# A change to a kernel

A Trainium2 kernel in raw Bass. Each change is traced through the code before it is run; then its result is given, and at the end why.

## The inputs

From the reference program:

~~~python
kernel_name = 'mk_prb_d1_jaxref_r8_0bf9f9'
~~~

The reference program's inputs, by name, type and shape:

~~~text
L0_attn_hidden_states: float32 [2, 1024, 512]
L0_attn_W_in: float32 [2048, 512]
L0_attn_conv_w: float32 [1024, 4]
L0_attn_conv_b: float32 [1024]
L0_attn_Wx: float32 [64, 1024]
L0_attn_dt_ln_w: float32 [32]
L0_attn_b_ln_w: float32 [16]
L0_attn_c_ln_w: float32 [16]
L0_attn_Wdt: float32 [1024, 32]
L0_attn_dt_bias: float32 [1024]
L0_attn_A: float32 [1024, 16]
L0_attn_D_param: float32 [1024]
L0_attn_W_out: float32 [512, 1024]
L0_ffn_qweight_gu: uint32 [64, 2752]
L0_ffn_qzeros_gu: uint32 [4, 344]
L0_ffn_scales_gu: float32 [4, 2752]
L0_ffn_g_idx_gu: int32 [512]
L0_ffn_qweight_down: uint32 [172, 512]
L0_ffn_qzeros_down: uint32 [10, 64]
L0_ffn_scales_down: float32 [10, 512]
L0_ffn_g_idx_down: int32 [1376]
~~~

## The kernel

This version passes the check below. Parts that the changes do not touch are left out, as marked.

~~~python
from contextlib import ExitStack
import concourse.bass as bass
from concourse import mybir
ALU = mybir.AluOpType
ACT = mybir.ActivationFunctionType
F32 = mybir.dt.float32
F32R = mybir.dt.float32r
U32 = mybir.dt.uint32
I32 = mybir.dt.int32
P = 128
T = 512
HID = 512
KT = HID // P
D = 1024
NC = D // P
N = 16
R = 32
XP = R + 2 * N
TAPS = 4
HALO = TAPS - 1
F = 1376
NF = -(-F // P)
# ... lines 23 to 27 left out
PAIR = 2
SPC = N // PAIR
STEPS = NC * SPC
FIRST = 0
NA, NBR = 4, 3
NDA, NHB = 4, 4
NGATE = 4
NCV = 3
# ... lines 36 to 52 stand in the diff
def at(steps, s):
# ... lines 54 to 91 stand in the diff
UNIT |= {("g", j): 3 * NC + 2 * j for j in range(NF)}
UNIT |= {("up", j): 3 * NC + 2 * j + 1 for j in range(NF)}
UNIT |= {("down", j): 3 * NC + 2 * NF + j for j in range(NF)}
UNITS = len(UNIT)
# ... lines 96 to 98 left out
def build(nc, x, W_in, conv_w, conv_b, Wx, dt_ln_w, b_ln_w, c_ln_w, Wdt, dt_bias, A, D_param, W_out,
          qw_gu, qz_gu, sc_gu, idx_gu, qw_d, qz_d, sc_d, idx_d, consts, out):
    tokens = x.shape[0] * x.shape[1]
# ... lines 102 to 108 stand in the diff
    with ctx:
        def sb(name, shape, dt=F32):
# ... lines 111 to 118 left out
        ring_a = sb("ring_a", [P, NA, 2, T], F32R)
        ring_b = sb("ring_b", [P, NBR, 2, T], F32R)
# ... lines 121 to 125 left out
        gate = sb("gate", [P, NGATE, T])
        ffn_e = sb("ffn_e", [P, T])
        ffn_g = sb("ffn_g", [P, T])
        ffn_u = sb("ffn_u", [P, T])
        h_hl = sb("h_hl", [P, 2, T], F32R)
# ... lines 131 to 150 left out
        shift = sb("shift", [P, 1], U32)
# ... lines 152 to 162 left out
        ps = ctx.enter_context(nc.psum_tensor("ps", [P, 8, T], F32))
        acc = ps[:, 0:4, :]
        PB = [ps[:, 4, :], ps[:, 5, :]]
# ... lines 166 to 175 left out
        stored = [sem(f"stored{k}") for k in range(4)]
        a_full = [sem(f"a_full{k}") for k in range(NA)]
        b_full = [sem(f"b_full{k}") for k in range(NBR)]
        wx_done = sem("wx_done")
        p_full = sem("p_full"); p_read = [sem("p_read0"), sem("p_read1")]
# ... lines 181 to 184 left out
        bc_stored = sem("bc_stored")
# ... lines 186 to 188 left out
        gate_ready = sem("gate_ready")
        h_ready = sem("h_ready"); hh_ready = sem("hh_ready"); hl_ready = sem("hl_ready")
        down_done = sem("down_done")
# ... lines 192 to 196 left out
        tok_full = [sem("tok_full0"), sem("tok_full1")]
        res_done = sem("res_done"); out_evac = sem("out_evac")
        tok_out = [sem("tok_out0"), sem("tok_out1")]
# ... lines 200 to 202 left out
        def chunk_no(i, c):
            return NC * i + (NC + c + 1)
        def added_no(i, s):
            return sum(PREADD) * i + sum(PREADD[k] if k >= 0 else 0 for k in range(s + 1)) if s >= 0 else (
                sum(PREADD) * i - sum(PREADD[k] for k in range(STEPS + s + 1, STEPS)))
        def limit(base, m):
            return cst[:, base:base + 1] if m is FIRST else cst[:, bass.ds(m + base, 1)]
# ... lines 210 to 238 stand in the diff
        wout_nat = bc_all[:, WORDS:WORDS + HID // P * D].rearrange("p (f d) -> p f d", f=HID // P)
        dword_tiles = [u, wout_nat[:, 0:HID // P, 0:HID]]
        dwords = [dword_tiles[j // NC][:, j % NC, :].bitcast(U32) for j in range(NF)]
# ... lines 242 to 260 left out
        STAGES = len(stage)
# ... lines 262 to 264 left out
        res_tile, out_tile = [conv[:, 2, :], e_cg[:]], [conv[:, 0, :], conv[:, 1, :]]
        DEQ = 3 * NC
        def unit_view(tile, n):
            kind, k = KIND[n]
            if kind in ("g", "up") and width(k) < P:
                return tile.rearrange("p a (k f) -> p a k f", k=KT)[:, :, :, 0:width(k)]
            if kind == "down":
                return tile[0:width(k)]
# ... lines 273 to 291 stand in the diff
                for tile, lo, hi in ((dword_tiles[0], 0, NC), (dword_tiles[1], NC, full)):
                    sp.dma_start(tile[r:P:8, 0:hi - lo, :].bitcast(U32),
                                 qw_d[P // 8 * lo:P // 8 * hi, :].rearrange("(j w) f -> w j f", w=P // 8)
# ... lines 295 to 303 stand in the diff
        @block.sync
        def _(sp):
            def load_x(m, block_no):
                for t in range(KT):
                    sp.dma_start(lnx[t], x_tok[block_no, t]).then_inc(ln_full, 16)
# ... lines 309 to 314 left out
            for n in range(UNITS):
                if n == NC:
# ... lines 317 to 319 left out
                    for r in range(8):
                        sp.dma_start(words[r:P:8, :, :],
                                     qw_gu.rearrange("(k w) f -> w k f", k=KT)).then_inc(words_full, 16)
                if n == DEQ + 1:
                    sp.wait_ge(prep_mm, DEQ)
                    load_down_words(sp)
                sp.wait_ge(prep_lo, n + 1)
# ... lines 327 to 380 stand in the diff
                for k, (a, b) in enumerate(((0, 0), (0, 1), (1, 0))):
                    last = nc.tensor.matmul(psum, stat(a), mov(b), start=start and k == 0, stop=stop and k == 2,
# ... lines 383 to 392 left out
            for n in range(UNITS):
# ... lines 394 to 409 left out
                for f in range(KT):
# ... lines 411 to 415 left out
                    elif kind in ("g", "up"):
                        col = (kind == "up") * F + k * P
                        rows = pick[:, f * P:(f + 1) * P]
# ... lines 419 to 422 left out
                if kind == "down":
                    rows = dpick[:, k * P:k * P + w]
                    nc.tensor.matmul(ps[0:w, n % 4, :], rows, dsc_parts, start=True, stop=True)
                    last = nc.tensor.matmul(ps[0:w, 4 + n % 4, :], rows, dz_rows, start=True, stop=True)
                last.then_inc(prep_mm, 1)
            pe.wait_ge(prep_lo, UNITS)
# ... lines 429 to 442 stand in the diff
                                  lambda b: xT[:, b, f, :], f == 0, f == KT - 1)
                last.then_inc(p_full, 1)
            def into_acc(ring, slot, rows, hl, last_of_block, done):
                for t in range(KT):
                    last = parts3(acc[:, t, :], lambda a: hl[0:rows, a, t * P:(t + 1) * P],
                                  lambda b: ring[0:rows, slot, b, :], False, last_of_block)
                last.then_inc(done, 1)
            def transposes(i, t):
                kind = ("xt", t)
                bank, _, _ = psum_use(i, kind)
                psum_free(pe, i, kind)
                for f in range(KT):
                    last = nc.tensor.transpose(PB[bank][:, f * P:(f + 1) * P], lnx[t][:, f * P:(f + 1) * P], ident)
                last.then_inc(p_full, 1)
            def x_project(m, c):
# ... lines 458 to 464 left out
            def mean_squares(i, m):
                bank, _, _ = psum_use(i, ("ms", 0))
                psum_free(pe, i, ("ms", 0))
                pe.wait_ge(sq_ready, m + 1)
                nc.tensor.matmul(PB[bank], mean_m[0:XP, :], sp_l[0:XP, 0, :], start=True, stop=True,
                                 skip_group_check=True).then_inc(p_full, 1)
            def delta_rows(i, c, m):
                bank, _, _ = psum_use(i, ("dtz", c))
                psum_free(pe, i, ("dtz", c))
                if m is not None:
# ... lines 475 to 493 stand in the diff
                    pe.wait_ge(pair_added, added_no(i, s))
                else:
                    pe.wait_ge(p_done, step_no(i, s))
                if g == 0:
                    pe.wait_ge(y_added, chunk_no(i, c - 1))
                pairs = 1 if PREADD[s] else PAIR
                for k in range(pairs):
# ... lines 501 to 516 stand in the diff
                for t in at(RES_STEP, s):
                    if t == 0:
                        pe.wait_ge(out_evac, KT * i + KT)
                    pe.wait_ge(tok_full[t % 2], 16 * (2 * i + (t // 2 + 1)))
# ... lines 521 to 551 stand in the diff
                for s in range(HEAD, STEPS):
                    step(i, s)
# ... lines 554 to 556 left out
        def _(act):
            links = [0, 0, 0]
            def link(ins, i):
                links[i is not None] += 1
                ins.then_inc(act_link, 1)
                n = links[i is not None]
                act.wait_ge(act_link, n if i is None else ACT_LINKS * i + (links[0] + n))
# ... lines 564 to 604 left out
            def x_high(i, t):
                bank, full, _ = psum_use(i, ("xt", t))
                act.wait_ge(p_full, full)
                nc.scalar.copy(xT[:, 0, :, t * P:(t + 1) * P],
                               PB[bank].rearrange("p (k t) -> p k t", k=KT)).then_inc(xh_ready, 1)
# ... lines 610 to 617 left out
            def u_tanh(m, c):
                act.wait_ge(cv_ready, NC * m + (c + 1))
                if m is not FIRST or c >= 1:
                    act.wait_ge(u_ready, NC * m + c)
                nc.scalar.activation(e_cg[:], conv[:, c % NCV, :], ACT.Tanh).then_inc(ue_ready, 1)
            def squares(m):
                act.wait_ge(wx_done, m + 1)
                if m is not FIRST:
                    act.wait_ge(delta_ready, NC // 2 * m)
                nc.scalar.activation(sp_l[0:XP, 0, :], M[0:XP, :], ACT.Square).then_inc(sq_ready, 1)
            def root_mean(i, m):
                bank, full, _ = psum_use(i, ("ms", 0))
                act.wait_ge(p_full, full)
                nc.scalar.activation(sp_l[0:XP, 0, :], PB[bank][0:XP, :], ACT.Sqrt,
                                     bias=eps_rms[0:XP, :]).then_inc(p_read[bank], 1)
            def store_bc(m):
                act.wait_ge(xdn_ready, m + 1)
                act.dma_start(bc_dram, xdn[R:XP, :]).then_inc(bc_stored, 16)
            def softplus(i, q, pairs, chunks):
# ... lines 637 to 645 left out
                for c in (2 * q, 2 * q + 1):
                    bank, _, read = psum_use(i, ("dtz", c))
# ... lines 648 to 650 left out
            def skip(i, c):
                act.wait_ge(yl_ready, chunk_no(i, c - 2))
                act.wait_ge(u_ready, NC * i + (c + 1))
                nc.scalar.activation(ud[:, c % 2, :], u[:, c % NC, :], ACT.Copy,
                                     scale=dpar[:, c % NC:c % NC + 1]).then_inc(ud_ready, 1)
            def y_high(i, c):
# ... lines 657 to 676 stand in the diff
                              ).then_inc(full[g], 16)
            def rows(i, g):
                act.wait_ge(dbu_done, step_no(i, g - SPC))
                broadcast(i, 0, B_bc, g, bb_full)
                act.wait_ge(p_done, step_no(i, g - SPC))
                broadcast(i, N, C_bc, g, cb_full)
            def rows_leave(i, ts):
                for t in ts:
                    if t == 0:
                        act.wait_ge(u_ready, NC * i + NC)
                        act.wait_ge(wout_done, chunk_no(i, -1))
                    if t >= 2:
                        act.wait_ge(tok_out[t % 2], 32 * i)
# ... lines 690 to 695 stand in the diff
                    rows(i, s + 2)
                if g == 0:
                    act.wait_ge(delta_ready, NC // 2 * i + (c // 2 + 1))
                act.wait_ge(nsum_done, step_no(i, s - NDA))
                for k in range(PAIR):
                    last = nc.scalar.activation(dA[:, s % NDA, k, :], delta[:, c % 4, :], ACT.Exp,
                                                scale=A_sb[:, c, g * PAIR + k:g * PAIR + k + 1])
# ... lines 703 to 732 stand in the diff
                    y_high(i, c - 1)
                if not first:
# ... lines 735 to 760 stand in the diff
            with act.Fori(0, BLOCKS) as i:
                links[1] = 0
# ... lines 763 to 772 left out
        def _(pool):
# ... lines 774 to 780 left out
            for n in range(DEQ, UNITS):
                pool.wait_ge(prep_hi, n + 1)
                nc.gpsimd.tensor_tensor(unit_view(stage[n % STAGES][:, 1:2, :], n),
                                        unit_view(w_deq[n % 2].rearrange("p (a t) -> p a t", a=1), n),
                                        unit_view(stage[n % STAGES][:, 0:1, :], n).bitcast(F32),
                                        ALU.subtract).then_inc(prep_lo, 1)
            pool.sem_inc(dbu_done, STEPS)
            pool.sem_inc(yl_ready, NC)
            def y_low(i, c):
# ... lines 790 to 795 stand in the diff
                    nc.gpsimd.tensor_tensor(dA[:, s % NDA, 0, :], dA[:, s % NDA, 0, :], dA[:, s % NDA, 1, :],
                                            ALU.add).then_inc(pair_added, 1)
            def step(i, s, first=False):
# ... lines 799 to 804 left out
                nc.gpsimd.tensor_tensor(hb[:, s % NHB, :, :], B_bc[:, g * PAIR:(g + 1) * PAIR, :],
                                        du[:, c % 2, :].unsqueeze(1).broadcast_to([P, PAIR, T]),
# ... lines 807 to 821 stand in the diff
                for s in range(HEAD, STEPS):
                    step(i, s)
# ... lines 824 to 826 left out
        def _(dve):
            links = [0, 0]
            def link(ins, i=None):
                links[i is not None] += 1
                ins.then_inc(vec_link, 1)
                n = links[i is not None]
                dve.wait_ge(vec_link, n if i is None else VEC_LINKS * i + (links[0] + n))
# ... lines 834 to 916 left out
            dve.sem_inc(scan_done, STEPS)
            dve.sem_inc(p_done, STEPS)
            dve.sem_inc(y_added, NC)
            dve.sem_inc(y_gated, NC)
# ... lines 921 to 927 stand in the diff
                                        xT[:, 0, :, t * P:(t + 1) * P].bitcast(F32), ALU.subtract
                                        ).then_inc(p_read[bank], 1)
                if t == KT - 1:
                    for b in range(2):
                        _, _, read = psum_use(i, ("xt", KT - 2 + b))
                        dve.wait_ge(p_read[psum_use(i, ("xt", KT - 2 + b))[0]], read)
                    dve.sem_inc(xt_ready, KT)
            def taps(i, m, c):
                bank, _, read = psum_use(i, ("u", c))
# ... lines 937 to 941 left out
                for k in range(TAPS - 1):
                    ins = nc.vector.scalar_tensor_tensor(conv[:, c % NCV, :], u_raw[:, c % NCV, k:k + T],
# ... lines 944 to 947 left out
            def u_silu(i, m, c):
                dve.wait_ge(ue_ready, NC * m + (c + 1))
                if m is not FIRST:
                    dve.wait_ge(ud_ready, NC * m + (c + 1))
                nc.vector.scalar_tensor_tensor(u[:, c, :], e_cg[:], 1.0, conv[:, c % NCV, :], ALU.add,
                                               ALU.mult).then_inc(u_ready, 1)
            def norm_rows(i, m):
                bank, _, read = psum_use(i, ("ms", 0))
# ... lines 956 to 961 left out
            def delta_pair(pairs, q=0):
                dve.wait_ge(sp_ready, pairs + 1)
                z = delta[:, q % 2 * 2:q % 2 * 2 + 2, :]
                nc.vector.scalar_tensor_tensor(z, z, 0.0, sp_l[:], ALU.max, ALU.add).then_inc(delta_ready, 1)
            def du_rows(c, chunks, pairs):
                if chunks is not FIRST:
                    dve.wait_ge(dbu_done, SPC * chunks + (STEPS - SPC))
                dve.wait_ge(delta_ready, pairs + 1)
# ... lines 970 to 985 stand in the diff
                n = c * N + g * PAIR
                return nc.vector.tensor_copy(carry[:, n:n + PAIR], hb[:, s % NHB, :, T - 1])
            def times_c(i, s):
                c, g = divmod(s, SPC)
                if c == 0:
# ... lines 991 to 996 stand in the diff
                dve.wait_ge(gate_ready, chunk_no(i, c))
                nc.vector.tensor_tensor(ud[:, c % 2, :], Y, ud[:, c % 2, :], ALU.add).then_inc(y_added, 1)
                dve.wait_ge(y_added, chunk_no(i, c))
                nc.vector.tensor_tensor(ud[:, c % 2, :], ud[:, c % 2, :], gate[:, c % NGATE, :],
                                        ALU.mult).then_inc(y_gated, 1)
            def step(i, s, first=False):
                loop = None if first else loop_block[0]
# ... lines 1004 to 1012 left out
                before = not first or s >= 1
                for k in range(PAIR):
# ... lines 1015 to 1019 left out
                    last = nc.vector.tensor_tensor_scan(hb[:, s % NHB, k, :], dA[:, s % NDA, k, :],
                                                        hb[:, s % NHB, k, :], carry[:, n:n + 1],
                                                        ALU.mult, ALU.add)
                last.then_inc(scan_done, 1)
# ... lines 1024 to 1062 stand in the diff
                links[1] = 0
                loop_block[0] = i
# ... lines 1065 to 1076 left out
    per = length // T
# ... lines 1078 to 1086 left out
def kernel(**inputs):
# ... lines 1088 to 1092 left out
    for name in _INS:
        a = np.ascontiguousarray(inputs[name])
        arrays[name] = a
        args.append(nc.dram_tensor(name, a.shape, mybir.dt.from_np(a.dtype), kind="ExternalInput").ap())
    shape = arrays[_INS[0]].shape
    arrays["consts"] = constants(shape[0], shape[1])
    args.append(nc.dram_tensor("consts", arrays["consts"].shape, F32, kind="ExternalInput").ap())
    args.append(nc.dram_tensor("out", shape, F32, kind="ExternalOutput").ap())
# ... lines 1101 to 1103 left out
~~~

## The check

Each version is built for the chip and then run in the instruction-level simulator with its race detector on. The run must end, and the outputs must be finite and agree with the reference within bounds. A version can fail by a data race, a semaphore race, a deadlock, NaN or inf, wrong values, a read of memory that it has not written, or a refusal by the build. The simulator fills memory that was never written with NaN and refuses most reads of bytes that still belong to an earlier tile.

## Change 1, to the kernel above

~~~diff
--- before.py
+++ after.py
@@ -36,17 +36,20 @@
 HEAD = 8
 POOL_LAG = 3
 SUM_LAG = 3
-FFN_STEP = [0] + [6 + (29 * j) // 9 for j in range(NF - 1)]
-DOWN_STEP = [8] + [s + 4 for s in FFN_STEP[1:]]
-GATE_STEP = [5 * c + 1 for c in range(NC)]
-DTZ_STEP = [2 * SPC * q - 5 for q in range(1, NC // 2)]
+G_STEP = [-6, 0] + [9 + (26 * j) // 8 for j in range(NF - 2)]
+UP_STEP = [s + 1 for s in G_STEP]
 RES_STEP = [8, 8, 8, 8]
+DOWN_STEP = [8, 11] + [s + 5 for s in G_STEP[2:]]
+HIGH_STEP = [-3, 9] + [s + 2 for s in UP_STEP[2:]]
+GATE_STEP = [-9, -7, -4, 4, 12, 20, 28, 36]
+EARLY = -10
+DTZ_STEP = [12 * q - 2 for q in range(1, NC // 2)]
 LOAD_X_STEP = 9
 LN_STEP = 30
-XT_STEP = [37, 37, 38, 38]
-U_STEP = [40 + (3 * c) // 2 for c in range(NC)]
+XT_STEP = [39, 39, 40, 40]
+U_STEP = [42 + (10 * c) // 7 for c in range(NC)]
 WX_STEP = [s + 5 for s in U_STEP]
-MS_STEP = 57
+MS_STEP = 58
 DTZ0_STEP = 60
 WOUT_STEP = [SPC * (c + 1) + 5 for c in range(NC - 1)] + [5]
 PREADD = [s % 4 != 3 for s in range(STEPS)]
@@ -54,38 +57,33 @@
     return [n for n, x in enumerate(steps) if x == s]
 def width(j):
     return min(P, F - j * P)
-def psum_order():
-    order = []
-    for s in range(STEPS + 1):
-        for j in at(FFN_STEP, s):
-            order += [("g", j), ("up", j)]
-        order += [("gate", c) for c in at(GATE_STEP, s)]
-        for q in at(DTZ_STEP, s):
-            order += [("dtz", 2 * q + 2), ("dtz", 2 * q + 3)]
-        order += [("xt", t) for t in at(XT_STEP, s)]
-        order += [("u", c) for c in at(U_STEP, s)]
-        if s == MS_STEP:
-            order.append(("ms", 0))
-        if s == DTZ0_STEP:
-            order += [("dtz", 0), ("dtz", 1)]
+def block_items(s):
+    return ([("g", j) for j in at(G_STEP, s)] + [("up", j) for j in at(UP_STEP, s)]
+            + [("gate", c) for c in at(GATE_STEP, s)])
+def items(s):
+    order = block_items(s)
+    for q in at(DTZ_STEP, s):
+        order += [("dtz", 2 * q + 2), ("dtz", 2 * q + 3)]
+    order += [("down", j) for j in at(DOWN_STEP, s)]
+    order += [("xt", t) for t in at(XT_STEP, s)]
+    order += [("u", c) for c in at(U_STEP, s)]
+    if s == MS_STEP:
+        order.append(("ms", 0))
+    if s == DTZ0_STEP:
+        order += [("dtz", 0), ("dtz", 1)]
+    order += [("wout", c) for c in at(WOUT_STEP, s)]
+    if s - STEPS >= EARLY:
+        order += block_items(s - STEPS)
     return order
-FIRST_ORDER = [("xt", t) for t in range(KT)] + [("u", c) for c in range(NC)] + [("ms", 0), ("dtz", 0), ("dtz", 1)]
-BLOCK_ORDER = psum_order()
-def ring_a_order():
-    order = []
-    for s in range(STEPS + 1):
-        order += [("gate", c) for c in at(GATE_STEP, s)]
-        order += [("u", c) for c in at(U_STEP, s)]
-        order += [("wout", c) for c in at(WOUT_STEP, s)]
-    return order
-def ring_b_order():
-    order = []
-    for s in range(STEPS + 1):
-        for j in at(FFN_STEP, s):
-            order += [("g", j), ("up", j)]
-        order += [("down", j) for j in at(DOWN_STEP, s)]
-    return order
-RING_A, RING_B = ring_a_order(), ring_b_order()
+ITERATION = [*range(HEAD, STEPS), *range(HEAD)]
+ALL_ITEMS = [x for s in ITERATION for x in items(s)]
+AHEAD = {x for s in range(EARLY, HEAD) for x in block_items(s)} | {("wout", NC - 1)}
+E_ORDER = [x for s in range(EARLY, STEPS) for x in block_items(s) if x[0] != "up"]
+PSUM_ORDER = [x for x in ALL_ITEMS if x[0] not in ("down", "wout")]
+RING_A = [x for x in ALL_ITEMS if x[0] in ("gate", "u", "wout")]
+RING_B = [x for x in ALL_ITEMS if x[0] in ("g", "up", "down")]
+PSUM_PRE = PSUM_ORDER.index(("xt", 0))
+A_PRE, B_PRE = RING_A.index(("u", 0)), RING_B.index(("g", 0))
 UNIT = {("u", c): c for c in range(NC)}
 UNIT |= {("gate", c): NC + c for c in range(NC)}
 UNIT |= {("wout", c): 2 * NC + c for c in range(NC)}
@@ -102,7 +100,7 @@
     BLOCKS = tokens // T
     PER_SEQ = x.shape[1] // T
     assert BLOCKS > 0
-    assert len(RING_A) % NA == 0 and len(RING_B) % NBR == 0 and NC % NA == 0
+    assert len(RING_A) % NA == 0 and len(RING_B) % NBR == 0 and len(set(ALL_ITEMS)) == len(ALL_ITEMS)
     x_tok = x.rearrange("b (k t p) h -> (b k) t p h", p=P, t=T // P)
     out_tok = out.rearrange("b (k t p) h -> (b k) t p h", p=P, t=T // P)
     ctx = ExitStack()
@@ -210,29 +208,34 @@
         def wait(eng, semaphore, count):
             if not (isinstance(count, int) and count <= 0):
                 eng.wait_ge(semaphore, count)
+        def iteration(i, kind):
+            back = kind in AHEAD
+            return (0, -1) if i is None else (i, -back)
+        def psum_at(i, shift, kind):
+            pos = PSUM_ORDER.index(kind)
+            bank, size = pos % 2, len(PSUM_ORDER)
+            per = len(range(bank, size, 2))
+            prologue = len([k for k in range(PSUM_PRE, size) if k % 2 == bank])
+            return (bank, size * i + (size * shift + size - PSUM_PRE + pos + 1),
+                    per * i + (per * shift + prologue + pos // 2 + 1))
         def psum_use(i, kind):
-            order = FIRST_ORDER if i is None else BLOCK_ORDER
-            pos = order.index(kind)
-            bank = pos % 2
-            nth = pos // 2 + 1
-            if i is None:
-                return bank, pos + 1, nth
-            per = (len(BLOCK_ORDER) + 1 - bank) // 2
-            before = (len(FIRST_ORDER) + 1 - bank) // 2
-            return (bank, len(BLOCK_ORDER) * i + (len(FIRST_ORDER) + pos + 1),
-                    per * i + (before + nth))
+            return psum_at(*iteration(i, kind), kind)
         def psum_free(eng, i, kind):
             bank, _, nth = psum_use(i, kind)
             wait(eng, p_read[bank], nth - 1)
-        def a_use(i, kind):
-            if i is None:
-                return kind[1] % NA, kind[1]
-            k = RING_A.index(kind)
-            return k % NA, len(RING_A) * i + (NC + k)
-        def fill_count(i, kind):
-            if i is None:
-                return kind[1] // NA + 1
-            return len(RING_A) // NA * i + (NC // NA + RING_A.index(kind) // NA + 1)
+        def fill(ring, pre, slots, i, shift, kind):
+            pos = ring.index(kind)
+            per = len(ring) // slots
+            prologue = len([k for k in range(pre, len(ring)) if k % slots == pos % slots])
+            return pos % slots, per * i + (per * shift + prologue + pos // slots + 1)
+        def unit_slot(eng, i, kind):
+            if kind in RING_A:
+                slot, times = fill(RING_A, A_PRE, NA, *iteration(i, kind), kind)
+                eng.wait_ge(a_full[slot], 16 * times)
+                return ring_a, slot
+            slot, times = fill(RING_B, B_PRE, NBR, *iteration(i, kind), kind)
+            eng.wait_ge(b_full[slot], 16 * times)
+            return ring_b, slot
         WORDS = 2 * F * KT
         win_tiles = [ssm[:, 0:NC * HID].rearrange("p (r h) -> p r h", r=NC), u]
         words = bc_all[:, 0:WORDS].bitcast(U32).rearrange("p (k f) -> p k f", k=KT)
@@ -273,19 +276,15 @@
             return tile
         def unit_dram(n):
             return unit_view(units[n].rearrange("p (a t) -> p a t", a=2), n)
-        def unit_used(sp, i, kind, back=0):
+        def unit_used(sp, i, shift, kind):
             if kind[0] == "down":
-                wait(sp, down_done, NF * i + (kind[1] + 1 - NF * back))
+                wait(sp, down_done, NF * i + (NF * shift + kind[1] + 1))
             elif kind == ("wout", NC - 1):
-                wait(sp, wout_done, chunk_no(i, -1 - NC * back))
+                wait(sp, wout_done, chunk_no(i, NC * shift + NC - 1))
             elif kind[0] == "wout":
-                wait(sp, wout_done, chunk_no(i, kind[1] - NC * back))
+                wait(sp, wout_done, chunk_no(i, NC * shift + kind[1]))
             else:
-                wait(sp, p_full, len(BLOCK_ORDER) * i + (psum_use(0, kind)[1] - len(BLOCK_ORDER) * back))
-        def ring_b_step(kind):
-            return (DOWN_STEP if kind[0] == "down" else FFN_STEP)[kind[1]]
-        def ring_a_step(kind):
-            return {"gate": GATE_STEP, "u": U_STEP, "wout": WOUT_STEP}[kind[0]][kind[1]]
+                wait(sp, p_full, psum_at(i, shift, kind)[1])
         def load_down_words(sp):
             full = F // P
             for r in range(8):
@@ -295,9 +294,7 @@
                                  ).then_inc(dwords_full, 16)
                 sp.dma_start(dwords[full][r:F - full * P:8, :], qw_d[P // 8 * full:, :]).then_inc(dwords_full, 16)
         def out_project(pe, into_acc, i, c):
-            unit = ("wout", c % NC)
-            slot, _ = a_use(i, unit)
-            pe.wait_ge(a_full[slot], 16 * fill_count(i, unit))
+            _, slot = unit_slot(pe, i, ("wout", c % NC))
             pe.wait_ge(yl_ready, chunk_no(i, c))
             into_acc(ring_a, slot, P, y_hl, c == -1, wout_done)
         block = ctx.enter_context(nc.Block())
@@ -327,54 +324,35 @@
                 sp.dma_start(unit_dram(n), unit_view(stage[n % STAGES].bitcast(F32), n)).then_inc(stored[n % STAGES], 16)
             for k in range(STAGES):
                 sp.wait_ge(stored[k], 16 * len(range(k, UNITS, STAGES)))
-            def load_a(i, kind):
-                slot, use = a_use(i, kind)
-                if i is None:
-                    if use >= NA:
-                        sp.wait_ge(p_full, psum_use(None, ("u", use - NA))[1])
-                else:
-                    k = RING_A.index(kind)
-                    if k >= NA:
-                        unit_used(sp, i, RING_A[k - NA])
-                    elif isinstance(i, int):
-                        sp.wait_ge(p_full, psum_use(None, ("u", NC - NA + k))[1])
-                    else:
-                        unit_used(sp, i, RING_A[k - NA], 1)
-                n = UNIT[kind]
-                sp.dma_start(unit_view(ring_a[:, slot].bitcast(F32), n), unit_dram(n)).then_inc(a_full[slot], 16)
-            def step(i, s):
-                for n, kind in enumerate(RING_B):
-                    if ring_b_step(kind) == s:
-                        if n < NBR:
-                            wait(sp, down_done, NF * i)
-                        else:
-                            unit_used(sp, i, RING_B[n - NBR])
-                        sp.dma_start(unit_view(ring_b[:, n % NBR].bitcast(F32), UNIT[kind]),
-                                     unit_dram(UNIT[kind])).then_inc(b_full[n % NBR], 16)
-                for kind in RING_A:
-                    if ring_a_step(kind) == s:
-                        load_a(i, kind)
-                for t in at(RES_STEP, s):
-                    if t == 0:
-                        sp.wait_ge(u_ready, NC * i + NC)
-                    elif t >= 2:
-                        sp.wait_ge(res_done, KT * i + (t - 1))
-                    sp.dma_start(res_tile[t % 2], x_tok[i, t]).then_inc(tok_full[t % 2], 16)
-                if s == LOAD_X_STEP:
-                    following = sp.snap((i + 1) % BLOCKS)
-                    sp.wait_ge(res_done, KT * i + KT)
-                    sp.wait_ge(tok_out[0], 32 * i + 16)
-                    sp.wait_ge(tok_out[1], 32 * i + 16)
-                    load_x(i + 1, following)
-            for c in range(NC):
-                load_a(None, ("u", c))
-            for s in range(HEAD):
-                step(0, s)
+            def load(i, shift, kind):
+                ring, pre, slots, tile, full = ((RING_A, A_PRE, NA, ring_a, a_full) if kind in RING_A
+                                                else (RING_B, B_PRE, NBR, ring_b, b_full))
+                pos, n = ring.index(kind), UNIT[kind]
+                before = pos - slots
+                if not (shift and before < pre):
+                    unit_used(sp, i, shift - (before < 0), ring[before])
+                sp.dma_start(unit_view(tile[:, pos % slots].bitcast(F32), n), unit_dram(n)).then_inc(
+                    full[pos % slots], 16)
+            for kind in ALL_ITEMS[ALL_ITEMS.index(("u", 0)):]:
+                if kind in UNIT:
+                    load(0, -1, kind)
             with sp.Fori(0, BLOCKS) as i:
-                for s in range(HEAD, STEPS):
-                    step(i, s)
-                for s in range(HEAD):
-                    step(i + 1, s)
+                for s in ITERATION:
+                    for t in at(RES_STEP, s):
+                        if t == 0:
+                            sp.wait_ge(u_ready, NC * i + NC)
+                        elif t >= 2:
+                            sp.wait_ge(res_done, KT * i + (t - 1))
+                        sp.dma_start(res_tile[t % 2], x_tok[i, t]).then_inc(tok_full[t % 2], 16)
+                    if s == LOAD_X_STEP:
+                        following = sp.snap((i + 1) % BLOCKS)
+                        sp.wait_ge(res_done, KT * i + KT)
+                        sp.wait_ge(tok_out[0], 32 * i + 16)
+                        sp.wait_ge(tok_out[1], 32 * i + 16)
+                        load_x(i + 1, following)
+                    for kind in items(s):
+                        if kind in UNIT:
+                            load(i, 0, kind)
         @block.tensor
         def _(pe):
             def parts3(psum, stat, mov, start, stop):
@@ -429,14 +407,7 @@
             pe.sem_inc(nsum_done, STEPS)
             pe.sem_inc(wout_done, NC)
             def project(i, kind, bank, w):
-                ring = ring_b if kind[0] in ("g", "up") else ring_a
-                if ring is ring_a:
-                    slot, _ = a_use(i, kind)
-                    pe.wait_ge(a_full[slot], 16 * fill_count(i, kind))
-                else:
-                    n = RING_B.index(kind)
-                    slot = n % NBR
-                    pe.wait_ge(b_full[slot], 16 * (len(RING_B) // NBR * i + (n // NBR + 1)))
+                ring, slot = unit_slot(pe, i, kind)
                 psum_free(pe, i, kind)
                 for f in range(KT):
                     last = parts3(PB[bank][0:w, :], lambda a: ring[:, slot, a, f * P:f * P + w],
@@ -475,19 +446,6 @@
                     pe.wait_ge(xdn_ready, m + 1)
                 nc.tensor.matmul(PB[bank], WdtT[:, c * P:(c + 1) * P], xdn[:], start=True, stop=True,
                                  skip_group_check=True).then_inc(p_full, 1)
-            for t in range(KT):
-                if t == 0:
-                    pe.wait_ge(ln_norm, 1)
-                transposes(None, t)
-            pe.wait_ge(xt_ready, KT)
-            for c in range(NC):
-                bank, _, _ = psum_use(None, ("u", c))
-                project(None, ("u", c), bank, P)
-            for c in range(NC):
-                x_project(0, c)
-            mean_squares(None, 0)
-            delta_rows(None, 0, 0)
-            delta_rows(None, 1, 0)
             def state_sum(i, s):
                 c, g = divmod(s, SPC)
                 if PREADD[s]:
@@ -501,16 +459,31 @@
                     last = nc.tensor.matmul(Y, ident, dA[:, s % NDA, k, :], start=(g == 0 and k == 0),
                                             stop=(g == SPC - 1 and k == pairs - 1), skip_group_check=True)
                 last.then_inc(nsum_done, 1)
+            def mlp(i, s):
+                for kind in block_items(s):
+                    bank, _, _ = psum_use(i, kind)
+                    project(i, kind, bank, width(kind[1]) if kind[0] in ("g", "up") else P)
+            def front(i, m, s):
+                for t in at(XT_STEP, s):
+                    if t == 0:
+                        pe.wait_ge(ln_norm, m + 1)
+                    transposes(i, t)
+                for c in at(U_STEP, s):
+                    if c == 0:
+                        pe.wait_ge(xt_ready, KT * m + KT)
+                    bank, _, _ = psum_use(i, ("u", c))
+                    project(i, ("u", c), bank, P)
+                for c in at(WX_STEP, s):
+                    x_project(m, c)
+                if s == MS_STEP:
+                    mean_squares(i, m)
+                if s == DTZ0_STEP:
+                    delta_rows(i, 0, m)
+                    delta_rows(i, 1, m)
             def step(i, s, first=False):
                 if not first or s >= SUM_LAG:
                     state_sum(i, s - SUM_LAG)
-                for j in at(FFN_STEP, s):
-                    for kind in (("g", j), ("up", j)):
-                        bank, _, _ = psum_use(i, kind)
-                        project(i, kind, bank, width(j))
-                for c in at(GATE_STEP, s):
-                    bank, _, _ = psum_use(i, ("gate", c))
-                    project(i, ("gate", c), bank, P)
+                mlp(i, s)
                 for q in at(DTZ_STEP, s):
                     delta_rows(i, 2 * q + 2, None)
                     delta_rows(i, 2 * q + 3, None)
@@ -521,31 +494,22 @@
                     nc.tensor.matmul(acc[:, t, :], ident, res_tile[t % 2], start=True, stop=False,
                                      skip_group_check=True).then_inc(res_done, 1)
                 for j in at(DOWN_STEP, s):
-                    n = RING_B.index(("down", j))
-                    pe.wait_ge(b_full[n % NBR], 16 * (len(RING_B) // NBR * i + (n // NBR + 1)))
+                    _, slot = unit_slot(pe, i, ("down", j))
                     pe.wait_ge(hl_ready, NF * i + (j + 1))
-                    into_acc(ring_b, n % NBR, width(j), h_hl, False, down_done)
-                for t in at(XT_STEP, s):
-                    if t == 0:
-                        pe.wait_ge(ln_norm, i + 2)
-                    transposes(i, t)
-                for c in at(U_STEP, s):
-                    if c == 0:
-                        pe.wait_ge(xt_ready, KT * i + 2 * KT)
-                    bank, _, _ = psum_use(i, ("u", c))
-                    project(i, ("u", c), bank, P)
-                for c in at(WX_STEP, s):
-                    x_project(i + 1, c)
-                if s == MS_STEP:
-                    mean_squares(i, i + 1)
-                if s == DTZ0_STEP:
-                    delta_rows(i, 0, i + 1)
-                    delta_rows(i, 1, i + 1)
+                    into_acc(ring_b, slot, width(j), h_hl, False, down_done)
+                if s >= HEAD:
+                    front(i, i + 1, s)
                 for c in at(WOUT_STEP, s):
                     if c < NC - 1:
                         out_project(pe, into_acc, i, c)
                     elif not first:
                         out_project(pe, into_acc, i, -1)
+                if s - STEPS >= EARLY:
+                    mlp(i + 1, s - STEPS)
+            for s in range(XT_STEP[0], STEPS):
+                front(None, FIRST, s)
+                if s - STEPS >= EARLY:
+                    mlp(0, s - STEPS)
             for s in range(HEAD):
                 step(0, s, True)
             with pe.Fori(0, BLOCKS) as i:
@@ -657,20 +621,6 @@
                 act.wait_ge(y_gated, chunk_no(i, c))
                 act.wait_ge(wout_done, chunk_no(i, c - 1))
                 nc.scalar.copy(y_hl[:, 0, :], ud[:, c % 2, :]).then_inc(yh_ready, 1)
-            for k in range(STAGES):
-                act.wait_ge(stored[k], 16 * len(range(k, UNITS, STAGES)))
-            for t in range(KT):
-                x_high(None, t)
-            for c in range(NC + 1):
-                if c < NC:
-                    u_evacuate(None, FIRST, c)
-                if c >= 1:
-                    u_tanh(FIRST, c - 1)
-            squares(FIRST)
-            root_mean(None, FIRST)
-            store_bc(FIRST)
-            softplus(None, 0, 0, 0)
-            skip(0, 0)
             def broadcast(i, rows, tile, g, full):
                 act.dma_start(tile[:, g * PAIR:(g + 1) * PAIR, :],
                               bc_dram[rows + g * PAIR:rows + (g + 1) * PAIR, :].partition_broadcast(P)
@@ -690,6 +640,57 @@
                     nc.scalar.copy(out_tile[t % 2], acc[:, t, :]).then_inc(out_evac, 1)
                     act.wait_ge(out_evac, KT * i + (t + 1))
                     act.dma_start(out_tok[loop_block[0], t], out_tile[t % 2]).then_inc(tok_out[t % 2], 16)
+            def tanh_buffer_free(i, kind):
+                pos = E_ORDER.index(kind)
+                before, n = E_ORDER[pos - 1]
+                if before == "g":
+                    wait(act, h_ready, NF * i + (n + 1 - NF * (pos == 0)))
+                else:
+                    act.wait_ge(gate_ready, chunk_no(i, n - NC * (pos == 0)))
+            def mlp(i, s):
+                for j in at(G_STEP, s - 1):
+                    w = width(j)
+                    bank, full, _ = psum_use(i, ("g", j))
+                    act.wait_ge(p_full, full)
+                    wait(act, hl_ready, NF * i + j)
+                    tanh_buffer_free(i, ("g", j))
+                    nc.scalar.activation(ffn_e[0:w, :], PB[bank][0:w, :], ACT.Tanh, scale=0.5)
+                    nc.scalar.mul(ffn_g[0:w, :], PB[bank][0:w, :], 0.5).then_inc(p_read[bank], 1)
+                for j in at(UP_STEP, s - 1):
+                    w = width(j)
+                    bank, full, _ = psum_use(i, ("up", j))
+                    act.wait_ge(p_full, full)
+                    nc.scalar.copy(ffn_u[0:w, :], PB[bank][0:w, :]).then_inc(p_read[bank], 1)
+                for j in at(HIGH_STEP, s):
+                    w = width(j)
+                    act.wait_ge(h_ready, NF * i + (j + 1))
+                    wait(act, down_done, NF * i + j)
+                    nc.scalar.copy(h_hl[0:w, 0, :], ffn_u[0:w, :]).then_inc(hh_ready, 1)
+                for c in at(GATE_STEP, s - 1):
+                    bank, full, _ = psum_use(i, ("gate", c))
+                    act.wait_ge(p_full, full)
+                    tanh_buffer_free(i, ("gate", c))
+                    act.wait_ge(y_gated, chunk_no(i, c - NGATE))
+                    nc.scalar.activation(ffn_e[:], PB[bank], ACT.Tanh, scale=0.5)
+                    nc.scalar.mul(gate[:, c % NGATE, :], PB[bank], 0.5).then_inc(p_read[bank], 1)
+            def front(i, m, s):
+                for t in at(XT_STEP, s - 1):
+                    x_high(i, t)
+                for c in at(U_STEP, s - 1):
+                    u_evacuate(i, m, c)
+                for c in at(U_STEP, s - 3):
+                    u_tanh(m, c)
+                if s == MS_STEP:
+                    squares(m)
+                    root_mean(i, m)
+                if s == DTZ0_STEP:
+                    store_bc(m)
+                if s == DTZ0_STEP + 1:
+                    softplus(i, 0, NC // 2 * m, NC * m - 2)
+                if s == DTZ0_STEP + 2:
+                    act.wait_ge(bc_stored, 16 * (m + 1))
+                    rows(m, 0)
+                    rows(m, 1)
             def step(i, s, first=False):
                 c, g = divmod(s, SPC)
                 if s + 2 < SPC:
@@ -703,30 +704,7 @@
                 last.then_inc(exp_done, 1)
                 if g == 6:
                     skip(i, c + 1)
-                for j in at(FFN_STEP, s - 1):
-                    w = width(j)
-                    bank, full, _ = psum_use(i, ("g", j))
-                    act.wait_ge(p_full, full)
-                    wait(act, hl_ready, NF * i + j)
-                    wait(act, gate_ready, chunk_no(i, -1) + sum(x < s - 1 for x in GATE_STEP))
-                    nc.scalar.activation(ffn_e[0:w, :], PB[bank][0:w, :], ACT.Tanh, scale=0.5)
-                    nc.scalar.mul(ffn_g[0:w, :], PB[bank][0:w, :], 0.5).then_inc(p_read[bank], 1)
-                    bank, full, _ = psum_use(i, ("up", j))
-                    act.wait_ge(p_full, full)
-                    nc.scalar.copy(ffn_u[0:w, :], PB[bank][0:w, :]).then_inc(p_read[bank], 1)
-                for j in at(FFN_STEP, s - 2):
-                    w = width(j)
-                    act.wait_ge(h_ready, NF * i + (j + 1))
-                    wait(act, down_done, NF * i + j)
-                    nc.scalar.copy(h_hl[0:w, 0, :], ffn_u[0:w, :]).then_inc(hh_ready, 1)
-                for cc in at(GATE_STEP, s - 1):
-                    bank, full, _ = psum_use(i, ("gate", cc))
-                    act.wait_ge(p_full, full)
-                    act.wait_ge(gate_ready, chunk_no(i, cc - 1))
-                    wait(act, h_ready, NF * i + sum(x <= s - 1 for x in FFN_STEP))
-                    act.wait_ge(y_gated, chunk_no(i, cc - NGATE))
-                    nc.scalar.activation(ffn_e[:], PB[bank], ACT.Tanh, scale=0.5)
-                    nc.scalar.mul(gate[:, cc % NGATE, :], PB[bank], 0.5).then_inc(p_read[bank], 1)
+                mlp(i, s)
                 for q in at(DTZ_STEP, s - 1):
                     softplus(i, q + 1, NC // 2 * i + (q + 1), NC * i + max(2 * q, 1))
                 if g == 4 and not (first and c == 0):
@@ -735,26 +713,17 @@
                     rows_leave(i, {6: (0, 1), 7: (2, 3)}.get(s, ()))
                 if s == LN_STEP + 1:
                     layer_norm(i + 1)
-                for t in at(XT_STEP, s - 1):
-                    x_high(i, t)
-                for cc in at(U_STEP, s - 1):
-                    u_evacuate(i, i + 1, cc)
-                for cc in at(U_STEP, s - 3):
-                    u_tanh(i + 1, cc)
-                if s == MS_STEP:
-                    squares(i + 1)
-                    root_mean(i, i + 1)
-                if s == DTZ0_STEP:
-                    store_bc(i + 1)
-                if s == DTZ0_STEP + 1:
-                    softplus(i, 0, NC // 2 * (i + 1), NC * i + (NC - 2))
-                if s == DTZ0_STEP + 2:
-                    act.wait_ge(bc_stored, 16 * (i + 2))
-                    rows(i + 1, 0)
-                    rows(i + 1, 1)
-            act.wait_ge(bc_stored, 16)
-            rows(0, 0)
-            rows(0, 1)
+                if s >= HEAD:
+                    front(i, i + 1, s)
+                if s - STEPS >= EARLY:
+                    mlp(i + 1, s - STEPS)
+            for k in range(STAGES):
+                act.wait_ge(stored[k], 16 * len(range(k, UNITS, STAGES)))
+            for s in range(XT_STEP[0], STEPS):
+                front(None, FIRST, s)
+                if s - STEPS >= EARLY:
+                    mlp(0, s - STEPS)
+            skip(0, 0)
             loop_block = [None]
             for s in range(HEAD):
                 step(0, s, True)
@@ -790,6 +759,12 @@
                 pool.wait_ge(yh_ready, chunk_no(i, c))
                 nc.gpsimd.tensor_tensor(y_hl[:, 1, :], ud[:, c % 2, :], y_hl[:, 0, :].bitcast(F32),
                                         ALU.subtract).then_inc(yl_ready, 1)
+            def mlp(i, s):
+                for j in at(HIGH_STEP, s):
+                    w = width(j)
+                    pool.wait_ge(hh_ready, NF * i + (j + 1))
+                    nc.gpsimd.tensor_tensor(h_hl[0:w, 1, :], ffn_u[0:w, :], h_hl[0:w, 0, :].bitcast(F32),
+                                            ALU.subtract).then_inc(hl_ready, 1)
             def pair_sum(i, s):
                 if PREADD[s]:
                     pool.wait_ge(p_done, step_no(i, s))
@@ -807,15 +782,15 @@
                                         ALU.mult).then_inc(dbu_done, 1)
                 if not first or s >= POOL_LAG:
                     pair_sum(i, s - POOL_LAG)
-                for j in at(FFN_STEP, s - 3):
-                    w = width(j)
-                    pool.wait_ge(hh_ready, NF * i + (j + 1))
-                    nc.gpsimd.tensor_tensor(h_hl[0:w, 1, :], ffn_u[0:w, :], h_hl[0:w, 0, :].bitcast(F32),
-                                            ALU.subtract).then_inc(hl_ready, 1)
+                mlp(i, s)
                 if g == 4 and not (first and c == 0):
                     y_low(i, c - 1)
                 if s == LN_STEP:
                     rsqrt_var(i + 1)
+                if s - STEPS >= EARLY:
+                    mlp(i + 1, s - STEPS)
+            for s in range(EARLY, 0):
+                mlp(0, s)
             for s in range(HEAD):
                 step(0, s, True)
             with pool.Fori(0, BLOCKS) as i:
@@ -921,7 +896,7 @@
             dve.sem_inc(gate_ready, NC)
             def x_low(i, t):
                 bank, _, _ = psum_use(i, ("xt", t))
-                m_count = (t + 1) if i is None else KT * (i + 1) + (t + 1)
+                m_count = (t + 1) if i is None else KT * i + (KT + t + 1)
                 dve.wait_ge(xh_ready, m_count)
                 nc.vector.tensor_tensor(xT[:, 1, :, t * P:(t + 1) * P],
                                         PB[bank].rearrange("p (k t) -> p k t", k=KT),
@@ -970,16 +945,6 @@
                 dve.wait_ge(u_ready, chunks + 1)
                 nc.vector.tensor_tensor(du[:, c % 2, :], delta[:, c % 4, :], u[:, c, :],
                                         ALU.mult).then_inc(du_ready, 1)
-            for t in range(KT):
-                x_low(None, t)
-            for c in range(NC + 1):
-                if c < NC:
-                    taps(None, FIRST, c)
-                if c >= 1:
-                    u_silu(None, FIRST, c - 1)
-            norm_rows(None, FIRST)
-            delta_pair(FIRST)
-            du_rows(0, FIRST, FIRST)
             def keep_state(i, s):
                 c, g = divmod(s % STEPS, SPC)
                 dve.wait_ge(scan_done, step_no(i, s))
@@ -991,6 +956,35 @@
                     dve.wait_ge(cb_full[g], 16 * (i + 1))
                 nc.vector.tensor_tensor(dA[:, s % NDA, :, :], hb[:, s % NHB, :, :],
                                         C_bc[:, g * PAIR:(g + 1) * PAIR, :], ALU.mult).then_inc(p_done, 1)
+            loop_block = [None]
+            def mlp(i, s):
+                for j in at(UP_STEP, s - 1):
+                    w = width(j)
+                    for kind in (("g", j), ("up", j)):
+                        bank, _, read = psum_use(i, kind)
+                        dve.wait_ge(p_read[bank], read)
+                    link(nc.vector.scalar_tensor_tensor(ffn_g[0:w, :], ffn_e[0:w, :], 1.0, ffn_g[0:w, :],
+                                                        ALU.add, ALU.mult), loop_block[0])
+                    nc.vector.tensor_tensor(ffn_u[0:w, :], ffn_g[0:w, :], ffn_u[0:w, :],
+                                            ALU.mult).then_inc(h_ready, 1)
+                for c in at(GATE_STEP, s - 1):
+                    bank, _, read = psum_use(i, ("gate", c))
+                    dve.wait_ge(p_read[bank], read)
+                    nc.vector.scalar_tensor_tensor(gate[:, c % NGATE, :], ffn_e[:], 1.0, gate[:, c % NGATE, :],
+                                                   ALU.add, ALU.mult).then_inc(gate_ready, 1)
+            def front(i, m, s):
+                for t in at(XT_STEP, s - 1):
+                    x_low(i, t)
+                for c in at(U_STEP, s - 2):
+                    taps(i, m, c)
+                for c in at(U_STEP, s - 4):
+                    u_silu(i, m, c)
+                if s == MS_STEP + 1:
+                    norm_rows(i, m)
+                if s == DTZ0_STEP + 2:
+                    delta_pair(NC // 2 * m)
+                if s == STEPS - 1:
+                    du_rows(0, NC * m, NC // 2 * m)
             def gated_y(i, c):
                 dve.wait_ge(nsum_done, step_no(i, SPC * (c + 1) - 1))
                 dve.wait_ge(ud_ready, chunk_no(i, c))
@@ -1024,39 +1018,21 @@
                 if before:
                     dve.wait_ge(vec_link, mark if loop is None else VEC_LINKS * loop + (links[0] + mark))
                     times_c(i, s - 1)
-                for j in at(FFN_STEP, s - 1):
-                    w = width(j)
-                    for kind in (("g", j), ("up", j)):
-                        bank, _, read = psum_use(i, kind)
-                        dve.wait_ge(p_read[bank], read)
-                    link(nc.vector.scalar_tensor_tensor(ffn_g[0:w, :], ffn_e[0:w, :], 1.0, ffn_g[0:w, :],
-                                                        ALU.add, ALU.mult), loop)
-                    nc.vector.tensor_tensor(ffn_u[0:w, :], ffn_g[0:w, :], ffn_u[0:w, :],
-                                            ALU.mult).then_inc(h_ready, 1)
-                for cc in at(GATE_STEP, s - 1):
-                    bank, _, read = psum_use(i, ("gate", cc))
-                    dve.wait_ge(p_read[bank], read)
-                    nc.vector.scalar_tensor_tensor(gate[:, cc % NGATE, :], ffn_e[:], 1.0, gate[:, cc % NGATE, :],
-                                                   ALU.add, ALU.mult).then_inc(gate_ready, 1)
+                mlp(i, s)
                 for q in at(DTZ_STEP, s - 2):
                     delta_pair(NC // 2 * i + (q + 1), q + 1)
                 if g == 5 and c < NC - 1:
                     du_rows(c + 1, NC * i + (c + 1), NC // 2 * i + (c + 1) // 2)
                 if s == LN_STEP:
                     ln_statistics(i, i + 1)
-                for t in at(XT_STEP, s - 1):
-                    x_low(i, t)
-                for cc in at(U_STEP, s - 2):
-                    taps(i, i + 1, cc)
-                for cc in at(U_STEP, s - 4):
-                    u_silu(i, i + 1, cc)
-                if s == MS_STEP + 1:
-                    norm_rows(i, i + 1)
-                if s == DTZ0_STEP + 2:
-                    delta_pair(NC // 2 * (i + 1))
-                if s == STEPS - 1:
-                    du_rows(0, NC * (i + 1), NC // 2 * (i + 1))
-            loop_block = [None]
+                if s >= HEAD:
+                    front(i, i + 1, s)
+                if s - STEPS >= EARLY:
+                    mlp(i + 1, s - STEPS)
+            for s in range(XT_STEP[0], STEPS):
+                front(None, FIRST, s)
+                if s - STEPS >= EARLY:
+                    mlp(0, s - STEPS)
             for s in range(HEAD):
                 step(0, s, True)
             with dve.Fori(0, BLOCKS) as i:
~~~

### Trace

1. Hunks in order.
- Schedule tables: G_STEP, UP_STEP, HIGH_STEP split apart; gate, dtz, xt and u steps move; EARLY = -10.
- `items`, ALL_ITEMS, AHEAD, E_ORDER, PSUM_ORDER, RING_A, RING_B and the PRE indices replace the old orders.
- `psum_at`, `fill`, `unit_slot`: counts for p_full, p_read, a_full, b_full.
- `unit_used`, `out_project`, `load`, SP loop: ring_a, ring_b.
- PE: `mlp`, `front`, prologue; PSUM banks 4, 5 and acc.
- ACT: `tanh_buffer_free`, `mlp`, `front`, prologue; ffn_e, ffn_g, ffn_u, gate, h_hl.
- Pool: `mlp` on HIGH_STEP. DVE: `mlp`, `front`, `x_low` count.

2. Tables. NC=8, SPC=8, STEPS=64, NF=11. G_STEP = -6, 0, 9, 12, 15, 18, 22, 25, 28, 31, 35. UP_STEP = -5, 1, 10, 13, 16, 19, 23, 26, 29, 32, 36. HIGH_STEP = -3, 9, 12, 15, 18, 21, 25, 28, 31, 34, 38. GATE_STEP = -9, -7, -4, 4, 12, 20, 28, 36. DTZ_STEP = 10, 22, 34. U_STEP = 42, 43, 44, 46, 47, 49, 50, 52.

3. PSUM counts. PSUM_ORDER holds 28 items before ("xt", 0) and 23 from it on, 51 in all. Prologue xt0: `size * shift + size - PSUM_PRE + pos + 1` = -51+51-28+28+1 = 1. Loop i=0, g2 at pos 0: 24, right after 23 prologue items. Reads: bank 0 has 26 per turn and 12 in the prologue, so xt0 gives -26+12+14+1 = 1; bank 1 has 25 and 11, so xt1 gives 1. For `mlp(i + 1, s - STEPS)` the kind is in AHEAD, so (i+1, -1) equals (i, 0). Counts agree.

4. Rings. RING_A has 24 entries over 4 slots, RING_B 33 over 3. g0 is RING_B position 29, slot 2: times = -11+2+9+1 = 1. down0 at position 0 gives 0+1+0+1 = 2, after up0 in slot 0. wout7 of turn i is released at chunk_no(i, 7) = 8i+16, which `out_project(i + 1, ..., -1)` reaches. These agree as well.

5. Does the SP prologue overwrite loads nobody consumes? It loads wout4, wout5, wout6 and wout7, and their wout_done waits (5 to 8) are already met by `pe.sem_inc(wout_done, NC)`. u6 then goes into wout4's slot with no wait on wout4's DMA. The Trainium skill's DMA page ("Two DMAs through the same engine are not ordered") says same-queue DMAs are not ordered on completion, so this is a possible race. The earlier version loaded wout7 unused under the same kind of release, and it ran clean under the detector, so detection here is doubtful. It remains a lesser suspicion.

6. PSUM rotation across the turn: ms (bank 0), g0 (1), up0 (0), dtz0 (1), dtz1 (0), gate2 (1). g0 needs the gate1 read, which ACT does at step 58 after root_mean; PE has issued ms already. dtz1 needs the up0 read at ACT step 60, and ACT's front at 60 waits on no dtz. gate2 needs the dtz0 read at ACT step 61; ACT's exp there needs state_sum(57), which PE issues at the start of its step 60. No cycle.

7. Is delta overwritten early by the moved dtz? Pair 2 is written at ACT step 23 into slots 0 and 1. The exps of chunk 1 end at step 15, which ACT's `nsum_done` wait at step 23, for step 19, covers, and the passed count 8i+2 covers du for chunks 0 and 1. Pair 3 at step 35 follows chunk 3's last exp at 31. The softplus wait lines are left out, as is what it does with `NC * m - 2` = -2 in the prologue; that cannot be judged.

8. The shared tanh buffer ffn_e. E_ORDER: gate0, gate1, g0, gate2, g1, gate3, g2, g3, gate4, g4, g5, gate5, g6, g7, g8, gate6, g9, g10, gate7. `tanh_buffer_free` waits for the preceding entry: for a "g", `wait(act, h_ready, NF * i + (n + 1 ...))`. Who raises h_ready? DVE in `mlp`, under `for j in at(UP_STEP, s - 1)`, after `dve.wait_ge(p_read[bank], read)` for both g and up. So release of ffn_e needs the up product evacuated by ACT. Does ACT evacuate it before asking for the buffer?

9. Early cases. g0: ACT tanh at -5, up0 copy at -4, DVE h at -4, gate2 tanh at ACT -3. The copy precedes the request. g1: tanh at 1, up1 at 2, gate3 at 5. g2: tanh at 10, up2 at 11, g3 at 13. All fine.

10. g3 and gate4 both stand at step 12, up3 at step 13. ACT runs `mlp(i, 13)`:
- `at(G_STEP, 12)` = [3]: tanh of g3 into ffn_e, ffn_g scaled, p_read raised.
- `at(UP_STEP, 12)` is empty, because UP_STEP[3] = 13. `at(HIGH_STEP, 13)` is empty.
- `at(GATE_STEP, 12)` = [4]: p_full of gate4, then `tanh_buffer_free(i, ("gate", 4))`. The preceding entry is ("g", 3), so ACT waits h_ready >= 11i+4.

The fourth h_ready of the block comes from DVE `mlp(i, 14)`, whose wait on p_read for ("up", 3) needs ACT's `nc.scalar.copy(ffn_u...)`. That copy stands under `at(UP_STEP, s - 1)` with s = 14, behind the blocked wait on ACT's own stream.

11. Could an initial increment on h_ready loosen it? The HIGH copy waits `h_ready, NF * i + (j + 1)` as its data-ready condition, and the removed gate code counted NF * i plus the FFN steps, with no offset. The count is exact: before DVE step 14 of i=0 only j = 0, 1, 2 have raised it, giving 3 against a need of 4. Removed code evacuated g and up together before any gate, so it had no such loop.

12. Do the other engines rescue it? No other instruction raises h_ready. PE can issue up3 once its bank frees, but nobody reads it. The pattern recurs at step 28 with g8 and gate6, where up8 is at 29.

13. Weighing. Counts, ring slots and bank rotation close. The unused wout DMAs are a possible race of a kind the earlier version also had. The ACT wait at step 13 of the first loop turn is a cycle ACT → h_ready → DVE → p_read(up3) → ACT, certain on every schedule. The expected result is that the kernel stops there.

Verdict before the run: it deadlocks (chance of passing: 4 in 100).

### Result

The version failed with a data race.

~~~text
RaceCondition: Single-core race (core 0)
WRITE(ring_a) without proper synchronization with prior op WRITE(ring_a) that updates a_full3 to 16, but this WRITE only waited on a_full3 >= 0. Both are SDMA packets (numbered per (queue, engine) ring, over the whole run, in the order their producers registered them): prior is packets on HWDGE queue of SP (qSPDynamicHW) engines 0,1,2,3,4,5,6,7,8,9,10,11,12,13,14,15 (#102 on engine 0); current is packets on HWDGE queue of SP (qSPDynamicHW) engines 0,1,2,3,4,5,6,7,8,9,10,11,12,13,14,15 (#106 on engine 0): same ring (engine 0), but no packet from #102 up to (not including) #106 carries DMB or WB [cut]
Prior Instruction I-217 :  SP DMACopy out=[dt.float32@ring_a_set+3072:[[4096, 128], [1, 1024]]] in=[dt.float32@weight_units_set+2621440:[[1024, 128], [1, 1024]]] queue=qSPDynamicHW mode=Copy oob_is_err=True cce_op=AluOpType.bypass single_packet=False ant_dge_precooked=True  update:S[a_full3]+=16
Current Instruction I-225 :  SP DMACopy wait:S[wout_done]>=5 out=[dt.float32@ring_a_set+3072:[[4096, 128], [1, 1024]]] in=[dt.float32@weight_units_set+786432:[[1024, 128], [1, 1024]]] queue=qSPDynamicHW mode=Copy oob_is_err=True cce_op=AluOpType.bypass single_packet=False ant_dge_precooked=True  update:S[a_full3]+=16
~~~

## Trying a fix

Step 5 found it: I-217 loads wout4 into slot 3 (a_full3 to 16), I-225 loads u6, its wout_done >= 5 met beforehand. wout5 to wout7 also go unread. SP must await each such fill. Steps 10 and 12 found the hidden cycle: gates 4 and 6 need their up's step.

~~~diff
--- before.py
+++ after.py
@@ -42,5 +42,5 @@
 DOWN_STEP = [8, 11] + [s + 5 for s in G_STEP[2:]]
 HIGH_STEP = [-3, 9] + [s + 2 for s in UP_STEP[2:]]
-GATE_STEP = [-9, -7, -4, 4, 12, 20, 28, 36]
+GATE_STEP = [-9, -7, -4, 4, 13, 20, 29, 36]
 EARLY = -10
 DTZ_STEP = [12 * q - 2 for q in range(1, NC // 2)]
@@ -337,4 +337,6 @@
                 if kind in UNIT:
                     load(0, -1, kind)
+                    if kind[0] == "wout":
+                        unit_slot(sp, None, kind)
             with sp.Fori(0, BLOCKS) as i:
                 for s in ITERATION:
~~~

SP waits 16, 48, 64 and 64 for wout4 to wout7, exactly the fills issued in their slots, so every overwrite follows landed data and no counts move. At steps 13 and 29 ACT copies the up product before the gate asks for ffn_e. Ring order stays; only PSUM positions swap, and their counts are derived. The left-out softplus wait with -2, or another fault behind the race, remains the risk. Chance of passing: 73 in 100.

The patched version passed the check.

The run confirms that the two hunks together pass the check; neither was tested alone, and the version was not run on a chip. The patch cures both faults. In SP's prologue, loads into other slots now wait as well. ACT handles a `G_STEP`, `UP_STEP` or `GATE_STEP` entry of step s in `mlp` at s + 1, so the copies and gate requests that the try puts at steps 13 and 29 come at ACT's steps 14 and 30. "SP must await each such fill" is too strong: leaving those loads out would also do, if the fill counts are recounted and the next load into each slot waits for the unit that is then really there (wout0 for u4, wout1 for gate1). Gates 4 and 6 need not take "their up's step" either, since one step before g3 and g8 also breaks the cycle.

## Why change 1 failed

The deciding rule is the one on the Trainium skill's DMA page: two writes on one queue are not ordered, and only the full completion count shows that data has landed. In the previous kernel wout4 to wout6 were loaded only inside the loop, where `out_project` waits on `a_full` before it raises `wout_done`. In the changed prologue nothing waits for the wout4 load before u6 is loaded over it, so a chip could leave wout4 bytes over u6.

The trace in hindsight. Step 5 found the exact pair: "u6 then goes into wout4's slot with no wait on wout4's DMA". It then let it go, because the earlier kernel loaded wout7 unused and passed. That treats one unreported pair as proof about another. In the older kernel, SP's waits on `res_done`, which follow full `tok_full` counts of later SP loads, stand between the wout7 load and the gate3 load over it. Nothing like them stands between wout4 and u6, so that pass settles nothing about u6. Step 5 also did not name wout6 over wout5, whose `wout_done` wait is likewise already met.

Step 13 ranked the faults wrongly. The u6 load is in SP's prologue, while the stopped ACT wait comes at step 13 of the first loop turn, so the race is met first.

The deadlock of steps 10 to 12 stands on the code, though no run showed it: the race ended the failing run before it. The patched version does not have it, because gate4 and gate6 move to table steps 13 and 29, so that ACT, at its steps 14 and 30, copies the up product before it asks for the buffer. The recounted PSUM and ring numbers in steps 3, 4 and 6 agree with the code.

To carry over. When a prologue is made to preload ring slots, check for each load whether anything waits on its completion semaphore before the slot is written again. A "consumer done" semaphore that starts with a preset count does not show that the earlier DMA has landed where the preset count alone already meets the wait.
